# A change to a kernel

A Trainium2 kernel in Tile for eight cores. Each change is traced through the code before it is run; then its result is given, and at the end why.

## The inputs

From the reference program:

~~~python
kernel_name = 'mk_decoder_postln_d1_seqx_r4_0be323'
~~~

The reference program's inputs, by name, type and shape, before any split over the cores:

~~~text
x: bfloat16 [16, 256, 256]
ctx_1024: bfloat16 [16, 256, 256]
L0_attn_A: bfloat16 [256]
L0_attn_B: bfloat16 [256, 256]
L0_attn_W: bfloat16 [256, 256]
L0_attn_b: bfloat16 [256]
L0_xattn_Wq: bfloat16 [256, 256]
L0_xattn_bq: bfloat16 [256]
L0_xattn_Wk: bfloat16 [256, 256]
L0_xattn_bk: bfloat16 [256]
L0_xattn_Wv: bfloat16 [256, 256]
L0_xattn_bv: bfloat16 [256]
L0_xattn_Wo: bfloat16 [256, 256]
L0_xattn_bo: bfloat16 [256]
L0_ffn_router_w1: bfloat16 [256, 128]
L0_ffn_router_w2: bfloat16 [128, 16]
L0_ffn_w1: bfloat16 [16, 256, 512]
L0_ffn_w2: bfloat16 [16, 256, 512]
L0_ffn_w3: bfloat16 [16, 512, 256]
~~~

## The kernel

This version passes the check below. Parts that the changes do not touch are left out, as marked.

~~~python
import numpy as np
import ml_dtypes
from contextlib import ExitStack
from types import SimpleNamespace
import concourse.bass as bass
from concourse import mybir
F32 = mybir.dt.float32
BF16 = mybir.dt.bfloat16
I32 = mybir.dt.int32
ACT = mybir.ActivationFunctionType
ALU = mybir.AluOpType
PSUM = bass.MemoryType.PSUM
WIN = 50
QW = 178
NPM = 5
def input_shard_spec():
    ax = ("core_a", "core_b", "hbm")
    return {"x": (ax, None, None), "ctx_1024": (ax, None, None)}
def _consts():
    pos = np.arange(256, dtype=np.float64)
    inv = 1.0 / 10000.0 ** (np.arange(0, 16, 2) / 16.0)
    fr = pos[None, :] * np.concatenate([inv, inv])[:, None]
    sgn = np.where(np.arange(16) < 8, -1.0, 1.0)[:, None]
    cos, sin = np.cos(fr), np.sin(fr) * sgn
    tabq = np.tile(np.concatenate([cos, sin], 0) / 4.0, (4, 1))
    tabkc = np.tile(cos, (8, 1))
    tabks = np.tile(sin, (8, 1))
# ... lines 28 to 36 left out
    iota = np.tile(np.arange(256)[None, :], (128, 1))
    parts = [np.eye(128), tabq, tabkc, tabks, m0, m1, ex.reshape(128, 256), iota]
    return np.concatenate(parts, 1).astype(ml_dtypes.bfloat16)
def _body(kx, safe):
    with ExitStack() as st:
        tc, nc, ins, out = kx.tc, kx.tc.nc, kx.ins, kx.out
        cb, cf, ti = kx.cb, kx.cf, kx.ti
        PE, DVE, SC, GP = nc.tensor, nc.vector, nc.scalar, nc.gpsimd
        cp = st.enter_context(tc.tile_pool(name="cp", bufs=1))
        wp = st.enter_context(tc.tile_pool(name="wp", bufs=1))
        rp = st.enter_context(tc.tile_pool(name="rp", bufs=2))
        psB = st.enter_context(tc.tile_pool(name="psB", bufs=2, space=PSUM))
        psC = st.enter_context(tc.tile_pool(name="psC", bufs=1, space=PSUM))
        est = ExitStack()
        ps = SimpleNamespace(E=est.enter_context(tc.tile_pool(name="psE", bufs=4, space=PSUM, reuse_waits="tile")))
        def pA2():
            return ps.A.tile([128, 1024], F32, tag="A", name="psA2")
        def pA(dt=F32):
            if ps.E is None:
                v = pA2()[:, 0:512]
            else:
                v = ps.E.tile([128, 512], F32, tag="E", name="psE1")[:]
            return v if dt == F32 else v.bitcast(BF16)
        def pB(dt=F32):
            t = psB.tile([128, 512], F32, tag="B", name="psB1")
            return t[:] if dt == F32 else t[:].bitcast(BF16)
        cd = psC.tile([128, 1024], F32, name="cd")
        def pD(dt=F32):
            v = cd[:, 512:1024]
            return v if dt == F32 else v.bitcast(BF16)
        cbt = cp.tile([128, 1920], BF16, name="cbt")
        def shared(tag, nm, kb=4):
            return cp.tile([128, kb * 512], BF16, tag=tag, name=nm)
        s5 = shared("S5", "xcn")
        xn = s5[:, 0:1024].rearrange("p (a b) -> p a b", a=4)
        cn = s5[:, 1024:2048].rearrange("p (a b) -> p a b", a=4)
        wn = {}
        s1 = shared("S1", "wn1")
        s3 = shared("S3", "wn2")
        s2 = shared("S2", "wtr")
        s4 = shared("S4", "xcT")
        s6 = shared("S6", "vaug")
        s7 = shared("S7", "kqcat", 9)
        def part(t, i, a=2):
            return t[:, i * 512:(i + 1) * 512].rearrange("p (a b) -> p a b", a=a)
        for i, n in enumerate(("L0_attn_B", "L0_attn_W", "L0_xattn_Wq", "L0_xattn_Wk")):
            wn[n] = part(s1, i)
        for i, n in enumerate(("L0_xattn_Wv", "L0_xattn_Wo")):
            wn[n] = part(s3, i)
        rows = cp.tile([1, 6, 256], BF16, name="rows")
        cft = cp.tile([128, 130], F32, name="cft")
        tit = cp.tile([64, 128], I32, name="tit")
        rw1 = cp.tile([128, 2, 128], BF16, name="rw1")
        rw2 = cp.tile([128, 16], BF16, name="rw2")
        def wload(eng, n):
            eng.dma_start(out=wn[n], in_=ins[n][:, :].rearrange("(j p) f -> p j f", p=128))
        def xload(b):
            nc.sync.dma_start(out=xn[:, 2 * b:2 * b + 2, :], in_=ins["x"][b].rearrange("(h p) d -> p h d", p=128))
        xload(0)
        nc.scalar.dma_start(out=cbt[:, 0:128], in_=cb[:, 0:128])
        wload(nc.sync, "L0_attn_B")
        nc.scalar.dma_start(out=cn, in_=ins["ctx_1024"][:, :, :].rearrange("b (h p) d -> p (b h) d", p=128))
        for i, n in enumerate(("L0_attn_A", "L0_xattn_bk", "L0_attn_b", "L0_xattn_bq", "L0_xattn_bv", "L0_xattn_bo")):
            nc.gpsimd.dma_start(out=rows[0:1, i, :], in_=ins[n][:].rearrange("(o d) -> o d", o=1))
        wload(nc.sync, "L0_attn_W")
        xload(1)
        wload(nc.scalar, "L0_xattn_Wk")
        wload(nc.sync, "L0_xattn_Wq")
        nc.scalar.dma_start(out=cbt[:, 128:], in_=cb[:, 128:])
        wload(nc.sync, "L0_xattn_Wv")
        nc.sync.dma_start(out=cft[:], in_=cf[:, :])
        wload(nc.sync, "L0_xattn_Wo")
        nc.sync.dma_start(out=rw1[:], in_=ins["L0_ffn_router_w1"][:, :].rearrange("(j p) f -> p j f", p=128))
        nc.sync.dma_start(out=rw2[:], in_=ins["L0_ffn_router_w2"][:, :])
        nc.sync.dma_start(out=tit[:], in_=ti[:, :])
        wg = []
        for g in range(4):
            wt = wp.tile([128, 12288], BF16, name=f"wt{g}")
            v = (wt[:, 0:4096].rearrange("p (e j f) -> p e j f", e=4, j=2),
                 wt[:, 4096:8192].rearrange("p (e j f) -> p e j f", e=4, j=2),
                 wt[:, 8192:12288].rearrange("p (e j f) -> p e j f", e=4, j=4))
            wg.append(v)
            for t, n in zip(v, ("L0_ffn_w1", "L0_ffn_w2", "L0_ffn_w3")):
                nc.sync.dma_start(out=t, in_=ins[n][g * 4:(g + 1) * 4].rearrange("e (j p) f -> p e j f", p=128))
        o = 128
        ident = cbt[:, 0:128]
        tabq = cbt[:, o:o + 256]; o += 256
        tabkc = cbt[:, o:o + 256]; o += 256
        tabks = cbt[:, o:o + 256]; o += 256
        mask = cbt[:, o:o + 512]; o += 512
        expand = cbt[:, o:o + 256]; o += 256
        iota = cbt[:, o:o + 256]
        identf = cft[:, 0:128]
        ones = cp.tile([1, 256], BF16, name="ones")
        DVE.memset(ones[:], 1.0)
        onec = cp.tile([128, 1], BF16, name="onec")
        DVE.memset(onec[:], 1.0)
        mhalf = cp.tile([128, 2], F32, name="mhalf")
# ... lines 135 to 137 left out
        rw2f = cp.tile([128, 32], F32, name="rw2f")
        DVE.memset(rw2f[:], 0.0)
        nb = cp.tile([64, 2], F32, name="nb")
        DVE.memset(nb[:], 0.0)
        pms = []
        def warm(n, dst=None, src=None):
            wz = cbt[:, 128:640] if src is None else src
            for _ in range(n):
                PE.matmul(cd[:, 0:512] if dst is None else dst, wz[:, 0:128], wz, start=True, stop=True, skip_group_check=True)
        for i in range(NPM):
            pm = cp.tile([128, 1336], BF16, name=f"pm{i}")
            pms.append(pm)
            if i == 0:
                DVE.memset(pm[:, 0:512], 0.0)
            DVE.memset(pm[:].rearrange("p (u x) -> p u x", u=2)[:, :, QW:334], 0.0)
        xT = s4[:, 0:1024].rearrange("p (a b) -> p a b", a=2)
        cT = s4[:, 1024:2048].rearrange("p (a b) -> p a b", a=2)
        def tr_act(src, dst, b, cpy, pool=None):
            p = (pool or pA)(BF16)
            for d in range(2):
                for t in range(2):
                    PE.transpose(p[:, d * 256 + t * 128:d * 256 + (t + 1) * 128], src[:, b * 2 + t, d * 128:(d + 1) * 128], ident)
            cpy(dst[:, :, b * 256:(b + 1) * 256], p[:, 0:512].rearrange("p (d t) -> p d t", d=2))
        def tr_w(n, pool=None):
            p = (pool or pA)(BF16)
            for k in range(2):
                for j in range(2):
                    PE.transpose(p[:, k * 256 + j * 128:k * 256 + (j + 1) * 128], wn[n][:, j, k * 128:(k + 1) * 128], ident)
            return p[:, 0:512]
        flat = lambda t: t.rearrange("p a b -> p (a b)")
        BT = part(s2, 0)
        WT = part(s2, 1)
        cols = cp.tile([128, 10], F32, name="cols")
        bperm = cp.tile([1, 16, 32], BF16, name="bperm")
        bks = cp.tile([1, 16, 16], BF16, name="bks")
        def acols():
            pcol = pD()
            PE.matmul(pcol[:, 0:1], rows[:, 0, 0:128], ones[0:1, 0:1], start=True, stop=True)
            PE.matmul(pcol[:, 1:2], rows[:, 0, 128:256], ones[0:1, 0:1], start=True, stop=True)
            DVE.tensor_copy(cols[:, 0:2], pcol[:, 0:2])
        hT = cp.tile([128, 2, 512], BF16, name="hT")
        def ssm_u(b):
            cs = slice(b * 256, (b + 1) * 256)
            pu = pB()
            for n in range(2):
                for k in range(2):
                    PE.matmul(pu[:, n * 256:(n + 1) * 256], BT[:, k, n * 128:(n + 1) * 128], xT[:, k, cs], start=(k == 0), stop=(k == 1))
            return pu
        def scan(b, pu, ns=(0, 1)):
            cs = slice(b * 256, (b + 1) * 256)
            for n in ns:
                DVE.tensor_tensor_scan(hT[:, n, cs], cols[:, n:n + 1].broadcast_to([128, 256]),
                                       pu[:, n * 256:(n + 1) * 256], 0.0, ALU.mult, ALU.add)
        def rstd_of(mv, nm):
            ve = rp.tile([128, 2], F32, name="ve" + nm, tag="ve")
            r = rp.tile([128, 2], F32, name="rstd" + nm, tag="rstd")
            GP.tensor_scalar(ve[:], mv[:, :, 1], 1e-5, None, ALU.add)
            GP.tensor_tensor(r[:], ve[:], mhalf[:], ALU.pow)
            return r
        x1t = cp.tile([128, 1024], F32, tag="S8", name="x1")
        x1 = x1t[:].rearrange("p (a b) -> p a b", a=4)
        x1T = cp.tile([128, 2, 512], BF16, name="x1T")
        def ln1_a(b):
            py = pB()
            for h in range(2):
                t = 2 * b + h
                pys = py[:, h * 256:(h + 1) * 256]
                PE.matmul(pys, ones[0:1, 0:128], rows[0:1, 2, :], start=(h == 0), stop=False, skip_group_check=True)
                PE.matmul(pys, ident, xn[:, t, :], start=False, stop=False, skip_group_check=True)
            return py
        def ln1_b(b, py):
            mv = rp.tile([128, 2, 2], F32, name="mv1", tag="mv")
            for n in range(2):
                for h in range(2):
                    t = 2 * b + h
                    PE.matmul(py[:, h * 256:(h + 1) * 256], hT[:, n, t * 128:(t + 1) * 128], WT[:, n, :], start=False, stop=(n == 1), skip_group_check=True)
            for h in range(2):
                bs = rp.tile([128, 6], F32, name="bs", tag="bs", bufs=4)
                DVE.bn_stats(bs[:], py[:, h * 256:(h + 1) * 256])
                DVE.bn_aggr(mv[:, h, :], bs[:])
            return py, mv, rstd_of(mv, "1")
        def ln1_x(b, py, mv, r):
            for h in range(2):
                DVE.tensor_scalar(x1[:, 2 * b + h, :], py[:, h * 256:(h + 1) * 256], mv[:, h, 0:1], r[:, h:h + 1], ALU.subtract, ALU.mult)
        def ln1_c(b):
            pt = pB()
            for h in range(2):
                for d in range(2):
                    PE.transpose(pt[:, d * 256 + h * 128:d * 256 + (h + 1) * 128], x1[:, 2 * b + h, d * 128:(d + 1) * 128], identf)
            SC.copy(x1T[:, :, b * 256:(b + 1) * 256], pt.rearrange("p (d t) -> p d t", d=2))
        wkA = s2[:, 1024:1536].rearrange("p (k h i) -> p k h i", k=2, i=16)
        wkB = s2[:, 1536:2048].rearrange("p (k h i) -> p k h i", k=2, i=16)
        wq = cp.tile([128, 2, 16, 32], BF16, name="wq")
        wvT = part(s3, 2)
        woT = part(s3, 3)
        kr = cp.tile([128, 2, 512], BF16, name="kr")
        kcat = s7[:, 0:2048].rearrange("p (a b) -> p a b", a=4)
        qcat = s7[:, 2048:4096].rearrange("p (a b) -> p a b", a=4)
        def prep_k():
            hv = lambda i: rows[:, i, :].rearrange("o (h i) -> o h i", i=16)
            GP.tensor_copy(bks[:, :, 0:8], hv(1)[:, :, 8:16])
            GP.tensor_copy(bks[:, :, 8:16], hv(1)[:, :, 0:8])
            GP.tensor_copy(bperm[:, :, 0:16], hv(3))
            GP.tensor_copy(bperm[:, :, 16:24], hv(3)[:, :, 8:16])
            GP.tensor_copy(bperm[:, :, 24:32], hv(3)[:, :, 0:8])
            srcs = [bperm[:].rearrange("o h i -> o (h i)")[:, g * 128:(g + 1) * 128] for g in range(4)]
            srcs += [rows[:, 1, 0:128], rows[:, 1, 128:256]]
            srcs += [bks[:].rearrange("o h i -> o (h i)")[:, g * 128:(g + 1) * 128] for g in range(2)]
            return srcs
        def kqcols(srcs):
            pc = pD()
            for i, s in enumerate(srcs):
                PE.matmul(pc[:, i:i + 1], s, ones[0:1, 0:1], start=True, stop=True)
            DVE.tensor_copy(cols[:, 2:10], pc[:, 0:8])
        def prep_wk():
            pv = tr_w("L0_xattn_Wk").rearrange("p (k h i) -> p k h i", k=2, i=16)
            SC.copy(wkA, pv)
            SC.copy(wkB[:, :, :, 0:8], pv[:, :, :, 8:16])
            SC.copy(wkB[:, :, :, 8:16], pv[:, :, :, 0:8])
        def prep_q():
            pv = tr_w("L0_xattn_Wq").rearrange("p (k h i) -> p k h i", k=2, i=16)
            SC.copy(wq[:, :, :, 0:16], pv)
            SC.copy(wq[:, :, :, 16:24], pv[:, :, :, 8:16])
            SC.copy(wq[:, :, :, 24:32], pv[:, :, :, 0:8])
        def kproj(b, m):
            cs = slice(b * 256, (b + 1) * 256)
            p = pB() if b else pA()
            for i, wk in enumerate((wkA, wkB)):
                for k in range(2):
                    PE.matmul(p[:, i * 256:(i + 1) * 256], wk[:, k].rearrange("p h i -> p (h i)")[:, m * 128:(m + 1) * 128], cT[:, k, cs], start=(k == 0), stop=(k == 1))
            return p
        def kstt(b, m, p):
            cs = slice(b * 256, (b + 1) * 256)
            t1 = rp.tile([128, 256], BF16, name="t1", tag="t1")
            t2 = rp.tile([128, 256], BF16, name="t2", tag="t2")
            DVE.scalar_tensor_tensor(t1[:], p[:, 0:256], cols[:, 6 + m:7 + m], tabkc, ALU.add, ALU.mult)
            DVE.scalar_tensor_tensor(t2[:], p[:, 256:512], cols[:, 8 + m:9 + m], tabks, ALU.add, ALU.mult)
            DVE.tensor_tensor(kr[:, m, cs], t1[:], t2[:], ALU.add)
        def kexp(b, gg):
            cs = slice(b * 256, (b + 1) * 256)
            p = pB() if b else pA()
            for i in range(2):
                PE.matmul(p[:, i * 256:(i + 1) * 256], expand[:, i * 128:(i + 1) * 128], kr[:, gg, cs], start=True, stop=True)
            SC.copy(kcat[:, gg * 2:gg * 2 + 2, cs], p.rearrange("p (g t) -> p g t", g=2))
        def vproj(b):
            p = pB() if b else pA()
            for h in range(2):
                t = 2 * b + h
                ps = p[:, h * 256:(h + 1) * 256]
                for k in range(2):
                    PE.matmul(ps, cT[:, k, t * 128:(t + 1) * 128], wvT[:, k, :], start=(k == 0), stop=False)
                PE.matmul(ps, ones[0:1, 0:128], rows[0:1, 4, :], start=False, stop=True)
            SC.copy(vaug[:, 2 * b:2 * b + 2, :, 0:16], p.rearrange("p (t h i) -> p t h i", t=2, i=16))
        def qproj(b, gg):
            cs = slice(b * 256, (b + 1) * 256)
            p = pB()
            for i in range(2):
                g = gg * 2 + i
                for k in range(2):
                    PE.matmul(p[:, i * 256:(i + 1) * 256], wq[:, k, g * 4:(g + 1) * 4, :].rearrange("p h i -> p (h i)"), x1T[:, k, cs], start=(k == 0), stop=(k == 1))
            return p
        def qstt(b, gg, p):
            cs = slice(b * 256, (b + 1) * 256)
            for i in range(2):
                g = gg * 2 + i
                DVE.scalar_tensor_tensor(qcat[:, g, cs], p[:, i * 256:(i + 1) * 256], cols[:, 2 + g:3 + g], tabq, ALU.add, ALU.mult)
        attnT = cp.tile([128, 2, 512], BF16, name="attnT")
        pmi = [0]
        mband = bass.AP(tensor=mask.tensor, offset=mask.offset, ap=[mask.ap[0], [0, 2], [334, 2], [1, QW]])
        recs = cp.tile([128, 4, 16], F32, name="recs")
        mneg = cp.tile([128, 512], BF16, name="mneg")
        GP.tensor_scalar(mneg[:], mask, -1.0, 1e9, ALU.add, ALU.mult)
        mnegb = bass.AP(tensor=mneg[:].tensor, offset=mneg[:].offset, ap=[mneg[:].ap[0], [334, 2], [1, QW]])
        if safe:
            mbias = cp.tile([128, 512], F32, name="mbias")
            DVE.tensor_scalar(mbias[:], mask, -1.0, 1e9, ALU.add, ALU.mult)
        def safe_pm(b, i):
            pm = pms[pmi[0] % NPM]
            pmi[0] += 1
            c = b * 256
            for u in range(2):
                j = (i % 2) * 2 + u
                r = slice(32 * j, 32 * j + 32)
                for qt in range(2):
                    S = pA()
                    PE.matmul(S[:, 0:256], qcat[r, i // 2, c + qt * 128:c + (qt + 1) * 128], kcat[r, i // 2, c:c + 256], start=True, stop=True)
                    sm = rp.tile([128, 256], F32, name="sm", tag="smx", bufs=1)
                    mx = rp.tile([128, 1], F32, name="mx", tag="mx")
                    e = rp.tile([128, 256], BF16, name="e", tag="t1")
                    DVE.tensor_tensor(sm[:], S[:, 0:256], mbias[:, qt * 256:(qt + 1) * 256], ALU.add)
                    DVE.tensor_reduce(mx[:], sm[:], mybir.AxisListType.X, ALU.max)
                    DVE.tensor_scalar(mx[:], mx[:], -1.0, None, ALU.mult)
                    SC.activation(e[:], sm[:], ACT.Exp, bias=mx[:, 0:1])
                    pt = pA(BF16)
                    for kt in range(2):
                        PE.transpose(pt[:, kt * 128:(kt + 1) * 128], e[:, kt * 128:(kt + 1) * 128], ident)
                    DVE.tensor_copy(pm[:, u * 668:u * 668 + 512].rearrange("p (k x) -> p k x", k=2)[:, :, qt * 128:(qt + 1) * 128],
                                    pt[:, 0:256].rearrange("p (k x) -> p k x", k=2))
            return pm
        pvb = {}
        def attn(b):
            c = b * 256
            pvs = pvb[b] = [pB(), pB()] if b else [cd[:, 0:512], cd[:, 512:1024]]
            blk = lambda t, w: t.rearrange("p (k w) -> p k w", w=w)[:, :, 0:QW]
            def scores(i):
                sc = pA2()[:]
                warm(1, sc[:, 0:512])
                if b:
                    for u in range(2):
                        PE.matmul(sc[:, u * 512:(u + 1) * 512].rearrange("p (k w) -> p k w", k=2)[:, :, 0:QW], ident, mnegb,
                                  start=True, stop=False, skip_group_check=True)
                for kt in range(2):
                    for u in range(2):
                        j = (i % 2) * 2 + u
                        r = slice(32 * j, 32 * j + 32)
                        PE.matmul(sc[:, u * 512 + kt * 256:u * 512 + kt * 256 + QW], kcat[r, i // 2, c + kt * 128:c + (kt + 1) * 128],
                                  qcat[r, i // 2, c + 78 * kt:c + 78 * kt + QW], start=(b == 0), stop=True, skip_group_check=True)
                return sc
            def softm(sc):
                pm = pms[pmi[0] % NPM]
                pmi[0] += 1
                v = blk(pm[:], 334)
                SC.activation(v, blk(sc, 256), ACT.Exp)
                if not b:
                    v4 = v.rearrange("p (u k) w -> p u k w", u=2)
                    DVE.tensor_tensor(v4, v4, mband, ALU.mult)
                return pm
            def pv(i, pm):
                for u in range(2):
                    h = i * 2 + u
                    for qt in range(2):
                        for kt in range(2):
                            o_ = u * 668 + kt * 256 + qt * 128
                            PE.matmul(pvs[qt][:, h * 32:h * 32 + 17], pm[:, o_:o_ + 128],
                                      vaug[:, b * 2 + kt, h, 0:17], start=(kt == 0), stop=(kt == 1))
            pl = []
            for i in range(8):
                pl.append(safe_pm(b, i) if safe else softm(scores(i)))
                if i >= 2:
                    pv(i - 2, pl[i - 2])
                if i < 7:
                    yield
            pv(6, pl[6])
            pv(7, pl[7])
            yield
        def norm(b):
            c = b * 256
            pvs = pvb[b]
            p = pD(BF16) if b else cd[:, 0:512].bitcast(BF16)
            for qt in range(2):
                rec = recs[:, b * 2 + qt, :]
                at = rp.tile([128, 256], BF16, name="at", tag="at")
                v = pvs[qt].rearrange("p (h w) -> p h w", w=32)
                DVE.reciprocal(rec, v[:, :, 16])
                DVE.tensor_tensor(at[:].rearrange("p (h w) -> p h w", w=16), v[:, :, 0:16],
                                  rec.rearrange("p (h o) -> p h o", o=1).broadcast_to([128, 16, 16]), ALU.mult)
                for d in range(2):
                    PE.transpose(p[:, d * 256 + qt * 128:d * 256 + (qt + 1) * 128], at[:, d * 128:(d + 1) * 128], ident)
            SC.copy(attnT[:, :, c:c + 256], p[:, 0:512].rearrange("p (d t) -> p d t", d=2))
        x2 = cp.tile([128, 4, 256], F32, name="x2")
        x2b = cp.tile([128, 4, 256], BF16, name="x2b")
        def post_a(b):
            x2p = rp.tile([128, 2, 256], F32, name="x2p", tag="x2p")
            mv = rp.tile([128, 2, 2], F32, name="mv2", tag="mv")
            p = pD()
            for h in range(2):
                PE.matmul(p[:, h * 256:(h + 1) * 256], ones[0:1, 0:128], rows[0:1, 5, :], start=(h == 0), stop=False, skip_group_check=True)
            for h in range(2):
                t = 2 * b + h
                for d in range(2):
                    PE.matmul(p[:, h * 256:(h + 1) * 256], attnT[:, d, t * 128:(t + 1) * 128], woT[:, d, :], start=False, stop=(d == 1), skip_group_check=True)
            bss = []
            for h in range(2):
                t = 2 * b + h
                DVE.tensor_tensor(x2p[:, h, :], p[:, h * 256:(h + 1) * 256], x1[:, t, :], ALU.add)
                bs = rp.tile([128, 6], F32, name="bs", tag="bs", bufs=4)
                bss.append(bs)
                if h:
                    DVE.bn_stats(bss[0][:], x2p[:, 0, :])
            DVE.bn_stats(bss[1][:], x2p[:, 1, :])
            for h in range(2):
                DVE.bn_aggr(mv[:, h, :], bss[h][:])
            return x2p, mv, rstd_of(mv, "2")
        def post_b(b, x2p, mv, r):
            for h in range(2):
                t = 2 * b + h
                DVE.tensor_scalar(x2[:, t, :], x2p[:, h, :], mv[:, h, 0:1], r[:, h:h + 1], ALU.subtract, ALU.mult)
                GP.tensor_copy(x2b[:, t, :], x2[:, t, :])
            pt = pD()
            for h in range(2):
                for d in range(2):
                    PE.transpose(pt[:, d * 256 + h * 128:d * 256 + (h + 1) * 128], x2[:, 2 * b + h, d * 128:(d + 1) * 128], identf)
            hi = rp.tile([128, 512], BF16, name="hi", tag="hi")
            SC.copy(hi[:], pt)
            return pt, hi
        def post_c(b, pt, hi):
            lo = rp.tile([128, 512], BF16, name="lo", tag="lo")
            DVE.tensor_tensor(lo[:], pt, hi[:], ALU.subtract)
            return hi, lo
        def router_a(b, hi, lo):
            ph = pD()
            for i, t in enumerate((hi, lo)):
                for k in range(2):
                    PE.matmul(ph[:, 0:256], rw1[:, k, :], t[:, k * 256:(k + 1) * 256], start=(i == 0 and k == 0), stop=(i == 1 and k == 1))
            th = rp.tile([128, 256], F32, name="th", tag="th", bufs=1)
            SC.activation(th[:], ph[:, 0:256], ACT.Tanh, scale=0.5)
            return ph, th
        def router_b(b, ph, th):
            sh = rp.tile([128, 256], F32, name="sh", tag="sh", bufs=1)
            DVE.scalar_tensor_tensor(sh[:], th[:], 1.0, ph[:, 0:256], ALU.add, ALU.mult)
            pl = pD()
            for hf in range(2):
                PE.matmul(pl[hf * 32:hf * 32 + 32, 0:128], rw2f[:], sh[:, hf * 128:(hf + 1) * 128], start=True, stop=True)
            return pl
        def topk(b, pl):
            lv = rp.tile([64, 192], F32, name="lv", tag="lv")
            lw = rp.tile([64, 128], F32, name="lw", tag="lw")
            tk[b] = lv
            DVE.scalar_tensor_tensor(lv[:, 0:128].bitcast(I32), pl[0:64, 0:128].bitcast(I32), -256, tit[:], ALU.bitwise_and, ALU.bitwise_or)
            cur = lv[:, 0:128]
            for r in range(8):
                v = lv[:, 128 + 8 * r:136 + 8 * r]
                DVE.max(v, cur)
                if r < 7:
                    DVE.match_replace(lw[:], v, cur, -3.0e38)
                    cur = lw[:]
                yield
        tk = {}
        def merge(b):
            lv = tk[b]
            M = rp.tile([16, 64], F32, name="M", tag="M")
            h1 = lv[32:48, 128:192]
            rev = bass.AP(tensor=h1.tensor, offset=h1.offset + 63, ap=[h1.ap[0], [-1, 64]])
            DVE.tensor_tensor(M[:], lv[0:16, 128:192], rev, ALU.max)
            ii = rp.tile([16, 64], I32, name="ii", tag="ii")
            idx = rp.tile([16, 64], BF16, name="idx", tag="idx")
            DVE.tensor_scalar(ii[:], M[:].bitcast(I32), 255, None, ALU.bitwise_and)
            DVE.tensor_copy(idx[:], ii[:])
            return M, idx
        def weights(b, M):
            lv = tk[b]
            sc = -0.5 if b else -1.0
            mx = rp.tile([16, 1], F32, name="mx", tag="mx1")
            DVE.tensor_tensor(mx[:], lv[0:16, 128:129], lv[32:48, 128:129], ALU.max)
            DVE.tensor_scalar(nb[0:16, b:b + 1], mx[:], sc, None, ALU.mult)
            DVE.tensor_scalar(nb[32:48, b:b + 1], mx[:], sc, None, ALU.mult)
            eL = rp.tile([64, 128], F32, name="eL", tag="eL", bufs=1)
            eM = rp.tile([16, 64], F32, name="eM", tag="eM", bufs=1)
            fn = ACT.Tanh if b else ACT.Exp
            SC.activation(eM[:], M[:], fn, bias=nb[0:16, b:b + 1], scale=-sc)
            SC.activation(eL[:], lv[:, 0:128], fn, bias=nb[:, b:b + 1], scale=-sc)
            if b:
                dL = rp.tile([64, 128], F32, name="dL", tag="dL", bufs=1)
                for t, n in ((eM, 16), (eL, 64)):
                    d = dL[0:n, 0:t[:].shape[1]]
                    DVE.tensor_scalar(d, t[:], -1.0, 1.0, ALU.mult, ALU.add)
                    DVE.reciprocal(d, d)
                    DVE.scalar_tensor_tensor(t[:], t[:], 1.0, d, ALU.add, ALU.mult)
            Z = rp.tile([64, 1], F32, name="Z", tag="Z")
            S = rp.tile([16, 2], F32, name="S", tag="S")
            DVE.tensor_reduce(S[:, 0:1], eM[:], mybir.AxisListType.X, ALU.add)
            DVE.tensor_reduce(Z[:], eL[:], mybir.AxisListType.X, ALU.add)
            DVE.tensor_tensor(S[:, 1:2], Z[0:16, :], Z[32:48, :], ALU.add)
            DVE.scalar_tensor_tensor(S[:, 0:1], S[:, 1:2], 1e-9, S[:, 0:1], ALU.mult, ALU.add)
            DVE.reciprocal(S[:, 0:1], S[:, 0:1])
            wv = rp.tile([16, 64], BF16, name="wv", tag="wv")
            DVE.tensor_scalar(wv[:], eM[:], S[:, 0:1], None, ALU.mult)
            return wv
# ... lines 506 to 508 left out
        def gather_a(b, idx, eg):
            if eg == 0:
                XTs.append(shared("S1" if b == 0 else "S3", f"XT{b}")[:].rearrange("p (d e c) -> p d e c", d=2, e=16))
                Ps[b] = shared("S5", f"P{b}")[:].rearrange("p (d e c) -> p d e c", d=2, e=16)
            P = Ps[b]
            pi = pD()
            for e in range(8):
                ee = eg * 8 + e
                PE.matmul(pi[:, e * 64:(e + 1) * 64], ident[0:16, ee:ee + 1].broadcast_to([16, 128]), idx[:], start=True, stop=True)
            ib = rp.tile([128, 512], BF16, name="ib", tag="ib", bufs=2)
            SC.copy(ib[:], pi)
            for hf in range(2):
                DVE.tensor_scalar(P[:, hf, eg * 8:(eg + 1) * 8, :].rearrange("p e c -> p (e c)"), ib[:], cft[:, 128 + hf:129 + hf], None, ALU.is_equal)
        def gather_b(b, eg, cps):
            P, XT = Ps[b], XTs[b]
            if b == 0:
                pa = pA2()
            for dt in range(2):
                pg = pB() if b else pa[:, dt * 512:(dt + 1) * 512]
                for hf in range(2):
                    PE.matmul(pg, x2b[:, b * 2 + hf, dt * 128:(dt + 1) * 128],
                              P[:, hf, eg * 8:(eg + 1) * 8, :].rearrange("p e c -> p (e c)"), start=(hf == 0), stop=(hf == 1))
                cps[dt](XT[:, dt, eg * 8:(eg + 1) * 8, :].rearrange("p e c -> p (e c)"), pg)
        def pt_cols(b, idx, wv):
            pc = pD()
            for i, t in enumerate((idx, wv)):
                for par in range(2):
                    PE.matmul(pc[par * 64:(par + 1) * 64, i * 8:(i + 1) * 8], t[:], ident[0:16, par:16:2], start=True, stop=True)
            wc = rp.tile([128, 16], F32, name="wc", tag="wc")
            DVE.tensor_copy(wc[:], pc[:, 0:16])
            PTt = cp.tile([128, 1024], F32, tag="S8", name="PT1")[:].bitcast(BF16) if b else shared("S4", "PT0")[:]
            PTs.append(PTt.rearrange("p (e c) -> p e c", e=8))
            return wc
        def pt_build(b, wc, p_, eng):
            eng.tensor_scalar(PTs[b][:, p_, :], iota, wc[:, p_:p_ + 1], wc[:, 8 + p_:9 + p_], ALU.is_equal, ALU.mult)
        def ffn(b, hooks):
            XT = XTs[b]
# ... lines 546 to 548 left out
            def combine(p_):
                for hf in range(2):
                    PE.matmul(acc[:, hf * 256:(hf + 1) * 256], PTs[b][:, p_, hf * 128:(hf + 1) * 128], Zt[:, p_],
                              start=(p_ == 0 and hf == 0), stop=(p_ == 7), skip_group_check=True)
            def gv(p_):
# ... lines 554 to 563 left out
                sg = rp.tile([128, 512], BF16, name="sg", tag="sg", bufs=3)
                SC.activation(sg[:], pg, ACT.Silu)
                hh = hhs[p_] = rp.tile([128, 8, 64], BF16, name="hh", tag="hh", bufs=3)
# ... lines 567 to 587 left out
        def tail(b, acc):
            chk = b == 0 and not safe
            W = 514 if chk else 512
            fin = cp.tile([128, W], BF16, name=f"fin{b}")
            if chk:
                ok = rp.tile([128, 64], F32, name="ok", tag="ok")
                okc = rp.tile([128, 1], F32, name="okc", tag="okc")
# ... lines 595 to 599 left out
            x3p = rp.tile([128, 2, 256], F32, name="x3p", tag="x2p")
            mv = rp.tile([128, 2, 2], F32, name="mv3", tag="mv")
            for h in range(2):
                DVE.tensor_tensor(x3p[:, h, :], acc[:, h * 256:(h + 1) * 256], x2[:, 2 * b + h, :], ALU.add)
                bs = rp.tile([128, 6], F32, name="bs", tag="bs", bufs=4)
# ... lines 605 to 609 left out
            evt = shared("S7", "every0", 9) if b == 0 else wp.tile([128, 12288], BF16, tag="wt0", name="every1")
            ev = evt[:, 0:8 * W].rearrange("p (r f) -> p r f", r=8)
            with tc.collective(replica_groups=[list(range(8))], shared_outs=[ev], sems=1) as cc:
                (recv,) = cc.sems
                cc.remote_dma_broadcast_einops(ev, fin[:], remote_sem=recv, repeat="R p f -> S p R f")
                cc.wait_inc(recv, 16, acquire=[ev])
            for h, eng in ((0, nc.sync), (1, nc.scalar if b else nc.sync)):
                eng.dma_start(out=out[:, :, :].rearrange("(r b) (h p) d -> b h p r d", r=8, p=128)[b, h],
                              in_=ev[:, :, h * 256:(h + 1) * 256])
            return ev
        def check(ev):
            okr = rp.tile([128, 1], BF16, name="okr", tag="okr")
            DVE.tensor_reduce(okr[:], ev[:, :, 512], mybir.AxisListType.X, ALU.min)
            po = pD()
            PE.matmul(po[0:1, 0:1], okr[:], onec[:], start=True, stop=True)
            DVE.tensor_copy(kx.okn[:], po[0:1, 0:1])
        E = mybir.EngineType
        st.enter_context(tc.manual_schedule(engines={E.PE, E.Activation, E.DVE}))
        step = lambda g: next(g, None)
        wz0 = pms[0][:, 0:512]
        warm(5, None, wz0)
        tr_act(xn, xT, 0, DVE.tensor_copy)
        warm(2, None, wz0)
        DVE.tensor_copy(flat(BT), tr_w("L0_attn_B"))
        acols()
        pu = ssm_u(0)
        SC.copy(flat(WT), tr_w("L0_attn_W"))
        tr_act(cn, cT, 0, SC.copy)
        scan(0, pu)
        tr_act(xn, xT, 1, DVE.tensor_copy)
        py = ln1_a(0)
        srcs = prep_k()
        prep_wk()
        l0 = ln1_b(0, py)
        kqcols(srcs)
        kp0 = kproj(0, 0)
        prep_q()
        kp1 = kproj(0, 1)
        kstt(0, 0, kp0)
        ln1_x(0, *l0)
        kexp(0, 0)
        pw = tr_w("L0_xattn_Wv")
        ln1_c(0)
        SC.copy(flat(wvT), pw)
        kstt(0, 1, kp1)
        q0 = qproj(0, 0)
        q1 = qproj(0, 1)
        qstt(0, 0, q0)
        kexp(0, 1)
        vproj(0)
        tr_act(cn, cT, 1, SC.copy)
        qstt(0, 1, q1)
        pu = ssm_u(1)
        est.close()
        ps.E = None
        ps.A = st.enter_context(tc.tile_pool(name="psA", bufs=2, space=PSUM, reuse_waits="tile"))
        g = attn(0)
        step(g)
        step(g)
        scan(1, pu, (0,))
        step(g)
        scan(1, pu, (1,))
        DVE.tensor_copy(flat(woT), tr_w("L0_xattn_Wo", pB))
        step(g)
        DVE.tensor_scalar(rw2f[:, 0:16], rw2[:], 0.5, None, ALU.mult)
        step(g)
        py = ln1_a(1)
        kp0 = kproj(1, 0)
        kstt(1, 0, kp0)
        step(g)
        step(g)
        step(g)
        l1 = ln1_b(1, py)
        norm(0)
        kp1 = kproj(1, 1)
        ln1_x(1, *l1)
        pa0 = post_a(0)
        ln1_c(1)
        kstt(1, 1, kp1)
        kexp(1, 0)
        q0 = qproj(1, 0)
        warm(4)
        qstt(1, 0, q0)
        pb0 = post_b(0, *pa0)
        q1 = qproj(1, 1)
        kexp(1, 1)
        vproj(1)
        warm(3)
        pc0 = post_c(0, *pb0)
        qstt(1, 1, q1)
        g = attn(1)
        step(g)
        ra0 = router_a(0, *pc0)
        step(g)
        rb0 = router_b(0, *ra0)
        tkg = topk(0, rb0)
        for i in range(6):
            step(g)
            step(tkg)
        step(tkg)
        step(tkg)
        M, idx = merge(0)
        gather_a(0, idx, 0)
        warm(2)
        gather_a(0, idx, 1)
        gather_b(0, 0, (SC.copy, DVE.tensor_copy))
        gather_b(0, 1, (SC.copy, DVE.tensor_copy))
        norm(1)
        wv = weights(0, M)
        wc0 = pt_cols(0, idx, wv)
        pt_build(0, wc0, 0, DVE)
        pt_build(0, wc0, 1, DVE)
        V = SimpleNamespace()
        def h0():
            V.pa = post_a(1)
            for p_ in range(2, 5):
                pt_build(0, wc0, p_, DVE)
        def h1():
            V.pb = post_b(1, *V.pa)
            for p_ in range(5, 8):
                pt_build(0, wc0, p_, DVE)
        def h2():
            V.ra = router_a(1, *post_c(1, *V.pb))
        def h3():
            V.tk = topk(1, router_b(1, *V.ra))
            step(V.tk)
        def rounds(n):
            def f():
                for _ in range(n):
                    step(V.tk)
            return f
        def h5():
            V.M, V.idx = merge(1)
            gather_a(1, V.idx, 0)
        def h6():
            gather_b(1, 0, (SC.copy, SC.copy))
            gather_a(1, V.idx, 1)
        def h7():
            gather_b(1, 1, (SC.copy, SC.copy))
# ... lines 749 to 758 left out
def kernel(tc, ins, outs):
    nc = tc.nc
    cb_np = _consts()
    cb = nc.inline_tensor(cb_np, name="cb")
# ... lines 763 to 766 left out
    cf = nc.inline_tensor(cf_np, name="cf")
    ti = nc.inline_tensor((np.arange(128, dtype=np.int32)[None, :] + 128 * (np.arange(64, dtype=np.int32)[:, None] >= 32)).astype(np.int32), name="ti")
    kx = SimpleNamespace(tc=tc, ins=ins, out=outs[0], cb=cb, cf=cf, ti=ti)
    with tc.tile_pool(name="gp", bufs=1) as gp:
        kx.okn = gp.tile([1, 1], I32, name="okn")
# ... lines 772 to 776 left out
~~~

## The check

Each version is built for the chip and then run in the instruction-level simulator with its race detector on. The run must end, and the outputs must be finite and agree with the reference within bounds. A version can fail by a data race, a semaphore race, a deadlock, NaN or inf, wrong values, a read of memory that it has not written, or a refusal by the build. The simulator fills memory that was never written with NaN and refuses most reads of bytes that still belong to an earlier tile. Tile gives a tile its slot at its first write; tiles of one tag take their slots in the order in which the code first writes them, while other ready work may be reordered; a deadlock over slots is found when the kernel is built.

## Change 1, to the kernel above

~~~diff
--- before.py
+++ after.py
@@ -67,45 +67,51 @@
         cbt = cp.tile([128, 1920], BF16, name="cbt")
         def shared(tag, nm, kb=4):
             return cp.tile([128, kb * 512], BF16, tag=tag, name=nm)
-        s5 = shared("S5", "xcn")
+        s5 = shared("S5", "xn_wo")
         xn = s5[:, 0:1024].rearrange("p (a b) -> p a b", a=4)
-        cn = s5[:, 1024:2048].rearrange("p (a b) -> p a b", a=4)
-        wn = {}
-        s1 = shared("S1", "wn1")
-        s3 = shared("S3", "wn2")
-        s2 = shared("S2", "wtr")
+        s1 = shared("S1", "wbw")
+        s3 = shared("S3", "wkqv")
         s4 = shared("S4", "xcT")
         s6 = shared("S6", "vaug")
         s7 = shared("S7", "kqcat", 9)
-        def part(t, i, a=2):
-            return t[:, i * 512:(i + 1) * 512].rearrange("p (a b) -> p a b", a=a)
-        for i, n in enumerate(("L0_attn_B", "L0_attn_W", "L0_xattn_Wq", "L0_xattn_Wk")):
-            wn[n] = part(s1, i)
-        for i, n in enumerate(("L0_xattn_Wv", "L0_xattn_Wo")):
-            wn[n] = part(s3, i)
+        def part(t, i, n=1):
+            return t[:, i * 512:(i + n) * 512].rearrange("p (a b) -> p a b", a=2)
+        BT, WT = part(s1, 0), part(s1, 1)
+        wkAB = s1[:, 1024:2048].rearrange("p (w k c) -> p w k c", w=2, k=2)
+        wqT = part(s3, 0)
+        wvT, woT = part(s3, 2), part(s3, 3)
+        xT, cT = part(s4, 0, 2), part(s4, 2, 2)
         rows = cp.tile([1, 6, 256], BF16, name="rows")
         cft = cp.tile([128, 130], F32, name="cft")
         tit = cp.tile([64, 128], I32, name="tit")
         rw1 = cp.tile([128, 2, 128], BF16, name="rw1")
         rw2 = cp.tile([128, 16], BF16, name="rw2")
-        def wload(eng, n):
-            eng.dma_start(out=wn[n], in_=ins[n][:, :].rearrange("(j p) f -> p j f", p=128))
-        def xload(b):
-            nc.sync.dma_start(out=xn[:, 2 * b:2 * b + 2, :], in_=ins["x"][b].rearrange("(h p) d -> p h d", p=128))
-        xload(0)
+        ident = cbt[:, 0:128]
+        def loadT(dst, src, nr):
+            if not safe:
+                nc.sync.dma_start_transpose(out=dst, in_=src)
+                return
+            for r in range(nr // 128):
+                nat = rp.tile([128, 256], BF16, name="nat", tag="t1")
+                nc.sync.dma_start(out=nat[:], in_=src[r * 128:(r + 1) * 128, :])
+                p = pA(BF16)
+                for j in range(2):
+                    PE.transpose(p[:, j * 128:(j + 1) * 128], nat[:, j * 128:(j + 1) * 128], ident)
+                DVE.tensor_copy(dst[:, :, r * 128:(r + 1) * 128], p[:, 0:256].rearrange("p (j r) -> p j r", j=2))
         nc.scalar.dma_start(out=cbt[:, 0:128], in_=cb[:, 0:128])
-        wload(nc.sync, "L0_attn_B")
-        nc.scalar.dma_start(out=cn, in_=ins["ctx_1024"][:, :, :].rearrange("b (h p) d -> p (b h) d", p=128))
+        nc.scalar.dma_start(out=xn, in_=ins["x"][:, :, :].rearrange("b (h p) d -> p (b h) d", p=128))
+        nc.scalar.dma_start(out=cbt[:, 128:], in_=cb[:, 128:])
+        nc.scalar.dma_start(out=cft[:], in_=cf[:, :])
         for i, n in enumerate(("L0_attn_A", "L0_xattn_bk", "L0_attn_b", "L0_xattn_bq", "L0_xattn_bv", "L0_xattn_bo")):
             nc.gpsimd.dma_start(out=rows[0:1, i, :], in_=ins[n][:].rearrange("(o d) -> o d", o=1))
-        wload(nc.sync, "L0_attn_W")
-        xload(1)
-        wload(nc.scalar, "L0_xattn_Wk")
-        wload(nc.sync, "L0_xattn_Wq")
-        nc.scalar.dma_start(out=cbt[:, 128:], in_=cb[:, 128:])
-        wload(nc.sync, "L0_xattn_Wv")
-        nc.sync.dma_start(out=cft[:], in_=cf[:, :])
-        wload(nc.sync, "L0_xattn_Wo")
+        loadT(xT, ins["x"][:, :, :].rearrange("b t d -> (b t) d"), 512)
+        loadT(BT, ins["L0_attn_B"][:, :], 256)
+        loadT(WT, ins["L0_attn_W"][:, :], 256)
+        loadT(cT, ins["ctx_1024"][:, :, :].rearrange("b t d -> (b t) d"), 512)
+        loadT(wkAB[:, 0], ins["L0_xattn_Wk"][:, :], 256)
+        loadT(wqT, ins["L0_xattn_Wq"][:, :], 256)
+        loadT(wvT, ins["L0_xattn_Wv"][:, :], 256)
+        loadT(woT, ins["L0_xattn_Wo"][:, :], 256)
         nc.sync.dma_start(out=rw1[:], in_=ins["L0_ffn_router_w1"][:, :].rearrange("(j p) f -> p j f", p=128))
         nc.sync.dma_start(out=rw2[:], in_=ins["L0_ffn_router_w2"][:, :])
         nc.sync.dma_start(out=tit[:], in_=ti[:, :])
@@ -119,7 +125,6 @@
             for t, n in zip(v, ("L0_ffn_w1", "L0_ffn_w2", "L0_ffn_w3")):
                 nc.sync.dma_start(out=t, in_=ins[n][g * 4:(g + 1) * 4].rearrange("e (j p) f -> p e j f", p=128))
         o = 128
-        ident = cbt[:, 0:128]
         tabq = cbt[:, o:o + 256]; o += 256
         tabkc = cbt[:, o:o + 256]; o += 256
         tabks = cbt[:, o:o + 256]; o += 256
@@ -150,23 +155,6 @@
             if i == 0:
                 DVE.memset(pm[:, 0:512], 0.0)
             DVE.memset(pm[:].rearrange("p (u x) -> p u x", u=2)[:, :, QW:334], 0.0)
-        xT = s4[:, 0:1024].rearrange("p (a b) -> p a b", a=2)
-        cT = s4[:, 1024:2048].rearrange("p (a b) -> p a b", a=2)
-        def tr_act(src, dst, b, cpy, pool=None):
-            p = (pool or pA)(BF16)
-            for d in range(2):
-                for t in range(2):
-                    PE.transpose(p[:, d * 256 + t * 128:d * 256 + (t + 1) * 128], src[:, b * 2 + t, d * 128:(d + 1) * 128], ident)
-            cpy(dst[:, :, b * 256:(b + 1) * 256], p[:, 0:512].rearrange("p (d t) -> p d t", d=2))
-        def tr_w(n, pool=None):
-            p = (pool or pA)(BF16)
-            for k in range(2):
-                for j in range(2):
-                    PE.transpose(p[:, k * 256 + j * 128:k * 256 + (j + 1) * 128], wn[n][:, j, k * 128:(k + 1) * 128], ident)
-            return p[:, 0:512]
-        flat = lambda t: t.rearrange("p a b -> p (a b)")
-        BT = part(s2, 0)
-        WT = part(s2, 1)
         cols = cp.tile([128, 10], F32, name="cols")
         bperm = cp.tile([1, 16, 32], BF16, name="bperm")
         bks = cp.tile([1, 16, 16], BF16, name="bks")
@@ -211,6 +199,8 @@
                 for h in range(2):
                     t = 2 * b + h
                     PE.matmul(py[:, h * 256:(h + 1) * 256], hT[:, n, t * 128:(t + 1) * 128], WT[:, n, :], start=False, stop=(n == 1), skip_group_check=True)
+            return py, mv
+        def ln1_s(b, py, mv):
             for h in range(2):
                 bs = rp.tile([128, 6], F32, name="bs", tag="bs", bufs=4)
                 DVE.bn_stats(bs[:], py[:, h * 256:(h + 1) * 256])
@@ -219,17 +209,22 @@
         def ln1_x(b, py, mv, r):
             for h in range(2):
                 DVE.tensor_scalar(x1[:, 2 * b + h, :], py[:, h * 256:(h + 1) * 256], mv[:, h, 0:1], r[:, h:h + 1], ALU.subtract, ALU.mult)
+        def ln1_xa(b, py, mv, r):
+            nmr = rp.tile([128, 2], F32, name="nmr", tag="nmr")
+            GP.tensor_tensor(nmr[:], mv[:, :, 0], r[:], ALU.mult)
+            GP.tensor_scalar(nmr[:], nmr[:], -1.0, None, ALU.mult)
+            for h in range(2):
+                SC.activation(x1[:, 2 * b + h, :], py[:, h * 256:(h + 1) * 256], ACT.Identity, bias=nmr[:, h:h + 1], scale=r[:, h:h + 1])
         def ln1_c(b):
-            pt = pB()
+            pt = pB() if b else pA()
             for h in range(2):
                 for d in range(2):
                     PE.transpose(pt[:, d * 256 + h * 128:d * 256 + (h + 1) * 128], x1[:, 2 * b + h, d * 128:(d + 1) * 128], identf)
             SC.copy(x1T[:, :, b * 256:(b + 1) * 256], pt.rearrange("p (d t) -> p d t", d=2))
-        wkA = s2[:, 1024:1536].rearrange("p (k h i) -> p k h i", k=2, i=16)
-        wkB = s2[:, 1536:2048].rearrange("p (k h i) -> p k h i", k=2, i=16)
-        wq = cp.tile([128, 2, 16, 32], BF16, name="wq")
-        wvT = part(s3, 2)
-        woT = part(s3, 3)
+        def swap(w, eng):
+            a, b_ = (w[:, i].rearrange("p k (h i) -> p k h i", i=16) for i in range(2))
+            eng.tensor_copy(b_[:, :, :, 0:8], a[:, :, :, 8:16])
+            eng.tensor_copy(b_[:, :, :, 8:16], a[:, :, :, 0:8])
         kr = cp.tile([128, 2, 512], BF16, name="kr")
         kcat = s7[:, 0:2048].rearrange("p (a b) -> p a b", a=4)
         qcat = s7[:, 2048:4096].rearrange("p (a b) -> p a b", a=4)
@@ -249,22 +244,12 @@
             for i, s in enumerate(srcs):
                 PE.matmul(pc[:, i:i + 1], s, ones[0:1, 0:1], start=True, stop=True)
             DVE.tensor_copy(cols[:, 2:10], pc[:, 0:8])
-        def prep_wk():
-            pv = tr_w("L0_xattn_Wk").rearrange("p (k h i) -> p k h i", k=2, i=16)
-            SC.copy(wkA, pv)
-            SC.copy(wkB[:, :, :, 0:8], pv[:, :, :, 8:16])
-            SC.copy(wkB[:, :, :, 8:16], pv[:, :, :, 0:8])
-        def prep_q():
-            pv = tr_w("L0_xattn_Wq").rearrange("p (k h i) -> p k h i", k=2, i=16)
-            SC.copy(wq[:, :, :, 0:16], pv)
-            SC.copy(wq[:, :, :, 16:24], pv[:, :, :, 8:16])
-            SC.copy(wq[:, :, :, 24:32], pv[:, :, :, 0:8])
         def kproj(b, m):
             cs = slice(b * 256, (b + 1) * 256)
             p = pB() if b else pA()
-            for i, wk in enumerate((wkA, wkB)):
+            for i, wk in enumerate((wkAB[:, 0], wkAB[:, 1])):
                 for k in range(2):
-                    PE.matmul(p[:, i * 256:(i + 1) * 256], wk[:, k].rearrange("p h i -> p (h i)")[:, m * 128:(m + 1) * 128], cT[:, k, cs], start=(k == 0), stop=(k == 1))
+                    PE.matmul(p[:, i * 256:(i + 1) * 256], wk[:, k, m * 128:(m + 1) * 128], cT[:, k, cs], start=(k == 0), stop=(k == 1))
             return p
         def kstt(b, m, p):
             cs = slice(b * 256, (b + 1) * 256)
@@ -275,7 +260,7 @@
             DVE.tensor_tensor(kr[:, m, cs], t1[:], t2[:], ALU.add)
         def kexp(b, gg):
             cs = slice(b * 256, (b + 1) * 256)
-            p = pB() if b else pA()
+            p = pB() if b else (pD() if gg else pA())
             for i in range(2):
                 PE.matmul(p[:, i * 256:(i + 1) * 256], expand[:, i * 128:(i + 1) * 128], kr[:, gg, cs], start=True, stop=True)
             SC.copy(kcat[:, gg * 2:gg * 2 + 2, cs], p.rearrange("p (g t) -> p g t", g=2))
@@ -290,7 +275,7 @@
             SC.copy(vaug[:, 2 * b:2 * b + 2, :, 0:16], p.rearrange("p (t h i) -> p t h i", t=2, i=16))
         def qproj(b, gg):
             cs = slice(b * 256, (b + 1) * 256)
-            p = pB()
+            p = pB() if b else pA()
             for i in range(2):
                 g = gg * 2 + i
                 for k in range(2):
@@ -335,14 +320,12 @@
                                     pt[:, 0:256].rearrange("p (k x) -> p k x", k=2))
             return pm
         pvb = {}
-        def attn(b):
+        def attn(b, modes):
             c = b * 256
-            pvs = pvb[b] = [pB(), pB()] if b else [cd[:, 0:512], cd[:, 512:1024]]
             blk = lambda t, w: t.rearrange("p (k w) -> p k w", w=w)[:, :, 0:QW]
             def scores(i):
                 sc = pA2()[:]
-                warm(1, sc[:, 0:512])
-                if b:
+                if modes[i] == "E":
                     for u in range(2):
                         PE.matmul(sc[:, u * 512:(u + 1) * 512].rearrange("p (k w) -> p k w", k=2)[:, :, 0:QW], ident, mnegb,
                                   start=True, stop=False, skip_group_check=True)
@@ -351,18 +334,21 @@
                         j = (i % 2) * 2 + u
                         r = slice(32 * j, 32 * j + 32)
                         PE.matmul(sc[:, u * 512 + kt * 256:u * 512 + kt * 256 + QW], kcat[r, i // 2, c + kt * 128:c + (kt + 1) * 128],
-                                  qcat[r, i // 2, c + 78 * kt:c + 78 * kt + QW], start=(b == 0), stop=True, skip_group_check=True)
+                                  qcat[r, i // 2, c + 78 * kt:c + 78 * kt + QW], start=(modes[i] != "E"), stop=True, skip_group_check=True)
                 return sc
-            def softm(sc):
+            def softm(sc, i):
                 pm = pms[pmi[0] % NPM]
                 pmi[0] += 1
                 v = blk(pm[:], 334)
                 SC.activation(v, blk(sc, 256), ACT.Exp)
-                if not b:
+                if modes[i] != "E":
                     v4 = v.rearrange("p (u k) w -> p u k w", u=2)
-                    DVE.tensor_tensor(v4, v4, mband, ALU.mult)
+                    (GP if modes[i] == "P" else DVE).tensor_tensor(v4, v4, mband, ALU.mult)
                 return pm
             def pv(i, pm):
+                if i == 0:
+                    pvb[b] = [pB(), pB()] if b else [cd[:, 0:512], cd[:, 512:1024]]
+                pvs = pvb[b]
                 for u in range(2):
                     h = i * 2 + u
                     for qt in range(2):
@@ -372,7 +358,7 @@
                                       vaug[:, b * 2 + kt, h, 0:17], start=(kt == 0), stop=(kt == 1))
             pl = []
             for i in range(8):
-                pl.append(safe_pm(b, i) if safe else softm(scores(i)))
+                pl.append(safe_pm(b, i) if safe else softm(scores(i), i))
                 if i >= 2:
                     pv(i - 2, pl[i - 2])
                 if i < 7:
@@ -627,94 +613,91 @@
         st.enter_context(tc.manual_schedule(engines={E.PE, E.Activation, E.DVE}))
         step = lambda g: next(g, None)
         wz0 = pms[0][:, 0:512]
-        warm(5, None, wz0)
-        tr_act(xn, xT, 0, DVE.tensor_copy)
-        warm(2, None, wz0)
-        DVE.tensor_copy(flat(BT), tr_w("L0_attn_B"))
+        warm(6, None, wz0)
         acols()
-        pu = ssm_u(0)
-        SC.copy(flat(WT), tr_w("L0_attn_W"))
-        tr_act(cn, cT, 0, SC.copy)
-        scan(0, pu)
-        tr_act(xn, xT, 1, DVE.tensor_copy)
-        py = ln1_a(0)
+        pu0 = ssm_u(0)
+        pu1 = ssm_u(1)
+        scan(0, pu0)
+        scan(1, pu1)
         srcs = prep_k()
-        prep_wk()
-        l0 = ln1_b(0, py)
+        swap(wkAB, GP)
+        wq = cp.tile([128, 2, 16, 32], BF16, name="wq")
+        wq4 = wqT.rearrange("p k (h i) -> p k h i", i=16)
+        SC.copy(wq[:, :, :, 0:16], wq4)
+        SC.copy(wq[:, :, :, 16:24], wq4[:, :, :, 8:16])
+        SC.copy(wq[:, :, :, 24:32], wq4[:, :, :, 0:8])
+        py0 = ln1_a(0)
+        py0 = ln1_b(0, py0)
+        l0 = ln1_s(0, *py0)
         kqcols(srcs)
         kp0 = kproj(0, 0)
-        prep_q()
         kp1 = kproj(0, 1)
+        py1 = ln1_a(1)
+        py1 = ln1_b(1, py1)
         kstt(0, 0, kp0)
         ln1_x(0, *l0)
         kexp(0, 0)
-        pw = tr_w("L0_xattn_Wv")
         ln1_c(0)
-        SC.copy(flat(wvT), pw)
         kstt(0, 1, kp1)
         q0 = qproj(0, 0)
         q1 = qproj(0, 1)
         qstt(0, 0, q0)
+        vproj(0)
+        qstt(0, 1, q1)
         kexp(0, 1)
-        vproj(0)
-        tr_act(cn, cT, 1, SC.copy)
-        qstt(0, 1, q1)
-        pu = ssm_u(1)
         est.close()
         ps.E = None
         ps.A = st.enter_context(tc.tile_pool(name="psA", bufs=2, space=PSUM, reuse_waits="tile"))
-        g = attn(0)
-        step(g)
-        step(g)
-        scan(1, pu, (0,))
-        step(g)
-        scan(1, pu, (1,))
-        DVE.tensor_copy(flat(woT), tr_w("L0_xattn_Wo", pB))
-        step(g)
         DVE.tensor_scalar(rw2f[:, 0:16], rw2[:], 0.5, None, ALU.mult)
-        step(g)
-        py = ln1_a(1)
+        g = attn(0, "DDDDDDDD")
+        step(g)
+        step(g)
+        l1 = ln1_s(1, *py1)
+        step(g)
         kp0 = kproj(1, 0)
+        step(g)
+        ln1_xa(1, *l1)
+        step(g)
         kstt(1, 0, kp0)
-        step(g)
-        step(g)
-        step(g)
-        l1 = ln1_b(1, py)
-        norm(0)
+        ln1_c(1)
         kp1 = kproj(1, 1)
-        ln1_x(1, *l1)
-        pa0 = post_a(0)
-        ln1_c(1)
-        kstt(1, 1, kp1)
+        step(g)
         kexp(1, 0)
         q0 = qproj(1, 0)
-        warm(4)
+        step(g)
+        kstt(1, 1, kp1)
+        step(g)
         qstt(1, 0, q0)
+        kexp(1, 1)
+        norm(0)
+        q1 = qproj(1, 1)
+        g = attn(1, "DPDDPDDD")
+        step(g)
+        pa0 = post_a(0)
+        qstt(1, 1, q1)
+        vproj(1)
+        step(g)
         pb0 = post_b(0, *pa0)
-        q1 = qproj(1, 1)
-        kexp(1, 1)
-        vproj(1)
-        warm(3)
+        step(g)
         pc0 = post_c(0, *pb0)
-        qstt(1, 1, q1)
-        g = attn(1)
         step(g)
         ra0 = router_a(0, *pc0)
         step(g)
         rb0 = router_b(0, *ra0)
+        step(g)
         tkg = topk(0, rb0)
-        for i in range(6):
-            step(g)
+        step(tkg)
+        step(g)
+        step(tkg)
+        step(g)
+        for _ in range(6):
             step(tkg)
-        step(tkg)
-        step(tkg)
         M, idx = merge(0)
         gather_a(0, idx, 0)
-        warm(2)
+        norm(1)
         gather_a(0, idx, 1)
         gather_b(0, 0, (SC.copy, DVE.tensor_copy))
         gather_b(0, 1, (SC.copy, DVE.tensor_copy))
-        norm(1)
         wv = weights(0, M)
         wc0 = pt_cols(0, idx, wv)
         pt_build(0, wc0, 0, DVE)
~~~

### Trace

1. The hunks in order.
- Tile setup: tag S2 goes. `s1` now holds BT, WT and wkAB, `s3` holds wqT, wvT and woT, and `s5` holds only xn.
- Loads: `loadT` uses `dma_start_transpose` on the sync queue, or in the safe body a plain load and PE transposes through rp tag "t1" and PSUM tag E.
- `tr_act`, `tr_w`, `flat`, `prep_wk` and `prep_q` go.
- ln1_b splits into ln1_b and ln1_s. `ln1_xa` is new, with rp tag "nmr".
- PSUM sources: ln1_c(0) and qproj(0) move to tag E, and kexp(0,1) moves to `pD`.
- attn takes `modes`, takes its B tiles inside `pv`, and drops its warm matmul.
- The driver is reordered.

2. Layout of the transposed loads. The old `tr_w` put `wn[n][:, j, k*128:(k+1)*128]` transposed at column `k*256 + j*128`, so BT[p,k,r] = W[r, k*128+p]. The safe branch writes `dst[:, :, r*128:(r+1)*128]` from `p[:, 0:256]` split by j, giving dst[p,j,row] = src[row, j*128+p], which agrees. For x, "(b t) d" gives column b*256+t, which `cs` and `t*128` expect. The `dma_start_transpose` call has the [128,2,R] destination and [R,256] source of the same map. How the builder maps a three-dimensional destination is not printed.

3. Is the transpose legal? The Trainium skill's DMA page wants HWDGE, an SBUF destination, a 2-byte dtype and a partition multiple of 16. The queue is sync. Sources have 256 or 512 rows of 256. The old kernel moved the same inputs over sync into BF16 tiles, and a cast is SWDGE only, so the sources are 2-byte. The same page warns that transposing streams on different queues corrupt each other. All eight transposes sit on sync, so there is one stream. Remote traffic beside a transpose is also warned of. Tile serializes transposes against remote sends, and the broadcast in `tail` depends on results derived from xT, cT and the weights. No fault found here.

4. Who writes what is read? xn comes whole from the scalar queue before ln1_a. `ident` is now a view taken before the loads, and `cbt[:, 0:128]` is issued before `loadT`, so safe-body transposes depend on it. wkAB[:,1] is written by `swap(wkAB, GP)`: b_[0:8] from a[8:16] and b_[8:16] from a[0:8], covering all 16 of each head. It is SBUF to SBUF, so legal on GpSimd. `wq` gets 0:16, 16:24 and 24:32 from wqT, all 32. kproj slices `wk[:, k, m*128:(m+1)*128]` of a [128,2,256] view, matching the old flattened "h i". Columns 512:1024 of s3 are unwritten, and no printed line reads them from this tile.

5. Reuse of shared tags. S1 becomes XT0 in gather_a(0,·,0); the last s1 reader is kproj(1,1), inside attn(0). S5 becomes P0 after ln1_a(1). S3 becomes XT1 in h5, after woT's last read in h0. S4 becomes PT0 after vproj(1). Each reader is written earlier, so the release can happen.

6. PSUM tag E, four slots, with PE, ACT and DVE in program order. kp0, kp1, kexp(0,0) and ln1_c(0) fill it. q0 needs a fifth: kstt(0,0) has already read kp0. q1 needs another: kexp's SC.copy and kstt(0,1) precede qstt. vproj(0) takes one left by kexp, ln1_c or kp1. No wait points forward. The safe body's extra E tiles are each freed by the DVE copy in the same loop trip.

7. PSUM tag B, two slots. pu0 and pu1 fill it; py0 follows scan(0), py1 follows scan(1). py1 stays live until ln1_xa. kproj(1,0) needs py0's slot, which ln1_x(0) freed. After ln1_xa and kstt(1,0), ln1_c(1) and kp1 take both. kexp(1,0) needs ln1_c(1)'s slot: its SC.copy is earlier on ACT. q0 then needs kexp's slot, freed by its own SC.copy, while kp1 waits for kstt(1,1). kexp(1,1) comes after kstt(1,1) and qstt(1,0), and q1 takes the other slot.

8. Could attn(1)'s pair starve? The pair is taken when `i == 0` in `pv`, reached at i=2, the third step. By then qstt(1,1) has read q1 and vproj(1)'s SC.copy is issued, both before the second step. Two slots are obtainable. gather_b(0) uses pA2, and norm(1) precedes any later b=1 gather. The deadlock question ends without a cycle.

9. Generator counts. attn needs eight steps. attn(0): two, then one after each of ln1_s, kproj(1,0), ln1_xa, kproj(1,1), qproj(1,0) and kstt(1,1): eight, then norm(0). attn(1): after creation, vproj, post_b, post_c, router_a, router_b and two topk steps: eight, before norm(1). topk: 1+1+6 = 8, so `128:192` of lv is complete at merge.

10. Operand order in attention. For b=1, i=0..3 read qcat groups 0 and 1 (qstt(1,0) earlier), and i=4..7 read 2 and 3 (qstt(1,1) after step 1). kexp(1,0) and (1,1) both precede. vproj(1) precedes the first pv. For b=0 all of these precede step 1.

11. Modes. Neither string has "E", so every score matmul has start=True over its own 178 columns and nothing accumulates. By the PSUM page, a start clears bits and not data, so earlier blocks stay. The warm matmul's other columns were never read: `blk(sc, 256)` takes 0:QW. Masking b=1 by multiplication uses the same `mband` as b=0; masked entries become zero, as the -1e9 term made them.

12. "P" runs `tensor_tensor` on GpSimd with v4 and mband, both SBUF bf16, [128,2,2,178]. No PSUM is involved. Its write of pm precedes the PE reads in trace order, so Tile adds that wait. pm is reused after five, with PE readers tracked.

13. cd users. kqcols, kexp(0,1), pv(0), norm(0), post_a(0), post_b, router and gather_a take cd in that order. ph is read by router_b before `pl` overwrites; `pt` is read by post_c before router_a. Nobody read what the removed warms wrote. Each reuse has its reader earlier.

14. ln1_xa: nmr = -(mean·r), and Identity gives py·r - mean·r, equal to (py-mean)·r up to fp32 rounding. ScalarE may read PSUM, with bias and scale as [128,1] SBUF columns. GP reads only mv, r and nmr in SBUF. mv and rstd have two slots; post_a(0) needs the third, after ln1_x(0) released the first.

15. Space: nmr adds a few bytes, and in the printed lines S2's 4 KiB is gone. Hidden lines of ffn, tail and kernel may use S2 or removed names; nothing is concluded from that.

16. Weighing. No printed line yields a cycle, an unwritten read or a wrong index. The riskiest new access is the transposed write into `wkAB[:, 0]` and its siblings; the safe branch's `dst[:, :, r * 128:(r + 1) * 128]` fixes the same layout. The remaining doubt is the builder accepting that destination. The forecast is a pass.

Verdict before the run: it passes the check (chance of passing: 73 in 100).

### Result

The version passed the check.

## Why change 1 passed

A near version deadlocked:

~~~text
concourse.bass_interp.DeadlockException: Deadlock detected!
Tile P0_729 (needed by I-740, InstTensorScalarPtr from kernel.py::507) is waiting for a slot of tag 'S5' of pool 'cp' (bufs=1); all of that tag's slots are held by xn_wo_118.
If the tiles on a line above must be live at the same time, raise bufs= for their tag or give some of them another tag.
Core 0, ins I-741, InstTensorScalarPtr from kernel.py::507 deadlocked waiting for instruction I-740, InstTensorScalarPtr from kernel.py::507 to start in instruction I-741
Core 0, ins I-743, InstReciprocal from kernel.py::377 deadlocked waiting for instruction I-741, InstTensorScalarPtr from kernel.py::507 to start in instruction I-743
[cut]
~~~

From that version to this one:

~~~diff
--- before.py
+++ after.py
@@ -80,5 +80,5 @@
         wkAB = s1[:, 1024:2048].rearrange("p (w k c) -> p w k c", w=2, k=2)
         wqT = part(s3, 0)
-        wvT, woT = part(s3, 2), part(s5, 2)
+        wvT, woT = part(s3, 2), part(s3, 3)
         xT, cT = part(s4, 0, 2), part(s4, 2, 2)
         rows = cp.tile([1, 6, 256], BF16, name="rows")
~~~

The placement of woT is where this could most easily have broken. Tag S5 has one slot, first held by `xn_wo`, and `gather_a(0, idx, 0)` writes P0 into that tag on DVE. In the passing version S5 holds only xn, whose last readers are in `ln1_a(1)`, long before. woT is `part(s3, 3)`. S3 is claimed by XT1, first written in `gather_b(1, 0, ...)` of h6, while woT's last reader is `post_a(1)` in h0.

The near version had `part(s5, 2)`, so `xn_wo` stayed live until `post_a(1)`. The message says P0 (needed by I-740) waits for S5, "held by xn_wo_118". I-741 waits behind I-740, and I-743, a reciprocal, behind I-741; it is likely the first one of `norm(1)`. `post_a(1)` reads attnT from `norm(1)`, so the release stands behind the very write that waits for it. This closing leg is read from the code, since the message is cut.

The rule comes from the message and the stated slot rule: a tag with bufs=1 passes on only after its holder's last reader, and DVE, listed in `manual_schedule`, keeps written order. The deadlock was found at build.

On a chip. No chip run of this version is shown, and a pass in the simulator leaves that open.

The trace in hindsight. The forecast was right. Step 5 decided it: it placed the last S5 readers in `ln1_a(1)`, before P0, and woT's last read in h0. One detail there is false: "S1 becomes XT0 in gather_a(0,·,0)" and "S3 becomes XT1 in h5" name the places of the tile() calls. The first writes, which take the slots, are in `gather_b(0, 0, ...)` and in h6. Both come later, so the conclusion stands. Step 3 also errs in saying that the old kernel moved the same inputs "over sync": `ctx_1024` and `L0_xattn_Wk` went over `nc.scalar`. A DMA issued there is HWDGE as well and cannot cast, so the conclusion that the sources are 2-byte stands. The order h0 before h6 follows from printed lines: h1 reads `V.pa`, h2 `V.pb`, h3 `V.ra`, `merge(1)` in h5 reads the `tk[1]` that h3 sets, and h6 reads the `V.idx` of h5. The generator counts recount to eight, eight and eight. The result settles step 2's doubt about the transposed destination for build and simulator only. Step 16 ranked that access above the S5 reuse, which the near version shows to be the tighter one.

To carry over. When a change packs a weight into a tile whose bufs=1 tag is later reused, check that the weight's last reader does not depend on work queued, on a manually scheduled engine, behind the first write of the tag's next tile.
